# A change to a kernel

A Trainium2 kernel in raw Bass. Each change is traced through the code before it is run; then its result is given, and at the end why.

## The inputs

From the reference program:

~~~python
kernel_name = 'mk_sandwich_d1_jaxref_r4_087db0'
_drawn_inputs = setup_inputs
def setup_inputs(seed: int=0):
    np.random.seed(seed)
    _w = jnp.asarray
    def _L0_attn_setup():
        import jax, jax.numpy as jnp
        import numpy as np
        N_EMBED = 512
        N_HEAD = 16
        HEAD_DIM = N_EMBED // N_HEAD
        def _rotate(x):
            x1, x2 = jnp.split(x, 2, axis=-1)
            return jnp.concatenate((-x2, x1), axis=-1)
        key = jax.random.key(seed)
        k1, k2, k3 = jax.random.split(key, 3)
        B, T = (2, 512)
        x = jax.random.normal(k1, (B, T, N_EMBED), dtype=jnp.float32)
        w_attn = jax.random.normal(k2, ((N_HEAD + 2) * HEAD_DIM, N_EMBED), dtype=jnp.float32) * 0.02
        w_out = jax.random.normal(k3, (N_EMBED, N_EMBED), dtype=jnp.float32) * 0.02
        return {'x': x, 'w_attn': w_attn, 'w_out': w_out}
    _L0_attn_in = _L0_attn_setup()
    def _L0_ffn_setup():
        import jax, jax.numpy as jnp
        import numpy as np
        key = jax.random.key(seed)
        k1, k2, k3, k4 = jax.random.split(key, 4)
        B, S, D_IN, D_OUT = (4, 1024, 512, 512)
        x = jax.random.normal(k1, (B, S, D_IN), dtype=jnp.float32)
        weight = jax.random.normal(k2, (D_OUT, D_IN), dtype=jnp.float32) * 0.02
        scale_weight = jax.random.uniform(k3, (D_OUT,), dtype=jnp.float32, minval=0.5, maxval=1.5)
        bias = jax.random.normal(k4, (D_OUT,), dtype=jnp.float32) * 0.02
        return {'x': x, 'weight': weight, 'scale_weight': scale_weight, 'bias': bias}
    _L0_ffn_in = _L0_ffn_setup()
    _d = {'L0_attn_x': _L0_attn_in['x'], 'L0_attn_w_attn': _L0_attn_in['w_attn'], 'L0_attn_w_out': _L0_attn_in['w_out'], 'L0_ffn_weight': _L0_ffn_in['weight'], 'L0_ffn_scale_weight': _L0_ffn_in['scale_weight'], 'L0_ffn_bias': _L0_ffn_in['bias']}
    _x0 = _d['L0_attn_x']
    _d['L0_attn_x'] = jax.random.normal(jax.random.fold_in(jax.random.key(seed), 1), (1, 2048, 512), dtype=_x0.dtype)
    del _x0
    return _d
def setup_inputs(seed=0):
    import zlib
    import numpy as np
    out = dict(_drawn_inputs(seed))
    spreads = {}
    factors = {}
    for name, (base, spread) in spreads.items():
        noise = np.random.default_rng([zlib.crc32(name.encode()), seed]).standard_normal(out[name].shape)
        drawn = base * np.exp(spread * noise) if base else spread * noise
        out[name] = jnp.asarray(drawn.astype(out[name].dtype))
    for name, factor in factors.items():
        out[name] = (out[name] * factor).astype(out[name].dtype)
    return out
~~~

## The kernel

This version passes the check below. Parts that the changes do not touch are left out, as marked.

~~~python
from contextlib import ExitStack
import concourse.bass as bass
from concourse import mybir
F32 = mybir.dt.float32
F32R = mybir.dt.float32r
ALU = mybir.AluOpType
ACT = mybir.ActivationFunctionType
AX = mybir.AxisListType
P = 128
T = 2048
E = 512
D = 32
H = E // D
QKV = E + 2 * D
KE = E // P
TILES = T // P
QB = 512
NQB = T // QB
UT = QB // P
HG = P // D
NG = NQB * H // HG
KC = T // P
KB = T // QB
QROWS = 3 * D
MROW = QROWS
AROWS = QROWS + 2
SCALE = float(D) ** -0.5
EPS = 1e-5
PV_LAG = 4
PRING = 8
MAXUNITS = HG * UT * KB // 2
MAX_PLAN = [0, 1, 2, 4, 1, 3, 2, 4, 2, 4, 2, 4, 2, 1, 0, 0]
assert sum(MAX_PLAN) == MAXUNITS and len(MAX_PLAN) == KC
TAKE_STEP = PV_LAG
TURN_STEP = KC - 2
FILLS = 3
def build(nc, x, w_qkv_t, w_out_t, w_ffn_t, ffn_scale, ffn_bias, cos, sin, eye, out):
    x_t = x.rearrange("b (t p) e -> p (b t) e", p=P)
    out_t = out.rearrange("b (t p) e -> p (b t) e", p=P)
    with ExitStack() as ctx:
        def sb(name, shape, dt=F32):
            return ctx.enter_context(nc.sbuf_tensor(name, shape, dt))
        def psum(name, shape):
# ... lines 44 to 101 stand in the diff
        den_ps = psum("den_ps", [P, QB])
# ... lines 103 to 117 stand in the diff
        rotated = sem("rotated")
        q_turned = sem("q_turned")
        hi_taken = sem("hi_taken")
        lo_taken = sem("lo_taken")
        q_filled = [[sem(f"q_filled{b}_{h}") for h in range(HG)] for b in range(2)]
# ... lines 123 to 130 left out
        exp_done = sem("exp_done")
        pv_done = sem("pv_done")
        pairs_summed = sem("pairs_summed")
        den_done = sem("den_done")
# ... lines 135 to 164 stand in the diff
        def span(eng, first, last, end, body, start=0):
            first = max(first, start)
            for i in range(start, first):
                body(i)
            if end - last > first:
                with eng.Fori(first, end - last) as i:
                    body(i)
            for i in range(max(first, end - last), end):
# ... lines 173 to 178 stand in the diff
            return not isinstance(tile, int) or 0 <= tile < TILES
        block = ctx.enter_context(nc.Block())
        @block.sync
        def _(sp):
            def load_x(t, u):
                sp.dma_start(x_in[:, u, :], x_t[:, bass.ds(t, 1), :]).then_inc(x_loaded[u], 16)
# ... lines 185 to 191 stand in the diff
                for u in range(4):
# ... lines 193 to 199 stand in the diff
            def fill(g, b):
                for h in range(HG):
                    rows = slice(h * D, (h + 1) * D)
                    for at, part in enumerate((q_hi, q_hi, q_lo)):
                        sp.dma_start(q_op[at * D:(at + 1) * D, b, h, :].bitcast(F32),
                                     part[rows, bass.ds(g, 1), :]).then_inc(q_filled[b][h], 16)
            def fill_max(g, b):
                sp.wait_ge(neg_taken, g + 1)
                sp.dma_start(q_op[MROW:MROW + 2, b, :, :].rearrange("r h (u q) -> r (h u) q", u=UT).bitcast(F32),
                             neg_t[:].bitcast(F32)).then_inc(m_filled, 16)
            sp.wait_ge(hi_taken, 2 * UT)
            sp.wait_ge(lo_taken, 2 * UT)
            fill(0, 0)
            fill_max(0, 0)
            def turn(j):
                for b in range(2):
                    g = 2 * j + b
                    if isinstance(g, int) and g == 0:
                        sp.wait_ge(hi_taken, 2 * TILES)
                        sp.wait_ge(lo_taken, 2 * TILES)
                    if isinstance(g, int) and g + 1 == NG:
                        break
                    wait(sp, qk_done, HG * KC * g)
# ... lines 223 to 254 stand in the diff
                for i in range(KC):
                    n = j * KC + i
                    wait(pool, exp_done, 2 * HG * (n + 1))
                    wait(pool, den_done, n - 1)
# ... lines 259 to 264 stand in the diff
                    s = 4 * j + u
                    if has(s - 1):
                        t, r = s - 1, (u - 1) % 4
                        pool.wait_ge(y_normed, t + 1)
                        pool.wait_ge(xe_loaded[r], 16 * ((j if r < 3 else j - 1) + 1))
                        wait(pool, xl2_ready, t - 3)
                        wait(pool, o_ready, t - 3)
                        nc.gpsimd.tensor_tensor(x1[:, r, :], xe_in[:, r, :], yn[:, (u - 1) % 2, :],
# ... lines 273 to 285 stand in the diff
                    if has(t + 1):
# ... lines 287 to 293 stand in the diff
                                             ACT.Copy).then_inc(v_taken, 1)
                    if has(t - 1):
                        act.wait_ge(q_turned, t)
                        nc.scalar.activation(q_hi[q_part(t - 1, (u - 1) % 4)].bitcast(F32R),
                                             o_ps[:].rearrange("p (q n) -> p q n", q=KE), ACT.Copy).then_inc(hi_taken, 1)
# ... lines 299 to 324 stand in the diff
                    for h in range(HG):
                        act.wait_ge(qk_done, HG * n + h + 1)
                        if h == 0:
                            wait(act, pv_done, n - PRING + 1)
                            wait(act, pairs_summed, j * KC + (i // 2 - PRING // 2 + 1))
                        nc.scalar.activation(probs[:, i % PRING, h * QB:(h + 1) * QB], s_ps[:, h % 2, :],
                                             ACT.Exp, scale=SCALE).then_inc(exp_done, 1)
                    if c == TURN_STEP and not (isinstance(j, int) and 2 * j + b + 1 == NG):
# ... lines 333 to 389 stand in the diff
                            nc.vector.tensor_tensor(
# ... lines 391 to 418 stand in the diff
                    dve.wait_ge(mx_done, n + 1)
                    nc.vector.tensor_reduce(max_part[:, k // 2, k % 2:k % 2 + 1], mx_ps[:, k % 2, :], AX.X,
                                            ALU.max).then_inc(mx_reduced, 1)
            def negate(g):
                n = HG * UT
                dve.wait_ge(mx_reduced, (g + 1) * MAXUNITS)
                wait(dve, neg_turned, g)
                nc.vector.tensor_reduce(neg_max[:], max_part[:], AX.X, ALU.max, negate=True).then_inc(neg_ready, 1)
                dve.wait_ge(neg_ready, g + 1)
                nc.vector.tensor_copy(neg_parts[:, 0:n].bitcast(F32R), neg_max[:]).then_inc(neg_split, 1)
                dve.wait_ge(neg_split, 2 * g + 1)
                nc.vector.tensor_tensor(neg_parts[:, n:2 * n].bitcast(F32R), neg_max[:], neg_parts[:, 0:n],
# ... lines 431 to 443 stand in the diff
                for b in range(2):
                    g = 2 * j + b
                    more = not (isinstance(g, int) and g + 1 == NG)
                    before = not (isinstance(g, int) and g == 0)
                    first = 0
                    for c in range(KC):
# ... lines 450 to 452 left out
                            if MAX_PLAN[c] and first == MAXUNITS:
                                negate(g + 1)
                        if c == TAKE_STEP and before:
# ... lines 456 to 512 stand in the diff
            def turn_tile(dst, src):
# ... lines 514 to 521 stand in the diff
                    if has(t + 1):
                        v = (u + 1) % 4
                        pe.wait_ge(normed, t + 2)
                        wait(pe, xT_ready, t)
                        turn_tile(s_ps[:, v % 2, :], xln[:, v, :]).then_inc(x_turned, 1)
                    if has(t):
# ... lines 528 to 537 stand in the diff
                        pe.wait_ge(rotated, 2 * t)
                        wait(pe, lo_taken, 2 * t - 2)
                        turn_tile(o_ps[:], q_rot[:, v, :])
                        nc.tensor.transpose(den_ps[0:QROWS, 0:P], k3[:, v, :], ident[:]).then_inc(q_turned, 1)
            span(pe, 1, 2, NQB + 1, slots_a, start=-1)
            def max_unit(g, b, k, fills):
                h, u, keys = k // (2 * UT), k // 2 % UT, k % 2 * 2 * QB
                if k % (2 * UT) == 0:
                    pe.wait_ge(q_filled[b][h], 16 * FILLS * fills)
                wait(pe, mx_reduced, g * MAXUNITS + k - 1)
                for half in range(2):
                    mm = nc.tensor.matmul(mx_ps[:, k % 2, half * QB:(half + 1) * QB],
                                          q_op[0:QROWS, b, h, u * P:(u + 1) * P],
                                          k_op[0:QROWS, keys + half * QB:keys + (half + 1) * QB],
                                          start=True, stop=True)
                mm.then_inc(mx_done, 1)
            def turn_max(g):
                pe.wait_ge(neg_split, 2 * (g + 1))
                nc.tensor.transpose(mx_ps[0:2 * HG * UT, 0, 0:P], neg_parts[:], ident[:]).then_inc(neg_turned, 1)
            def scores(n, b, c, h):
                wait(pe, exp_done, HG * n + h - 1)
                nc.tensor.matmul(s_ps[:, h % 2, :], k_op[:, c * P:(c + 1) * P], q_op[:, b, h, :],
                                 start=True, stop=True).then_inc(qk_done, 1)
            def weighted_sum(n, c):
                pe.wait_ge(exp_done, HG * (n + 1))
                for h in range(HG):
                    last = nc.tensor.matmul(o_ps[h * D:(h + 1) * D, :], v_sb[:, c, :],
                                            probs[:, c % PRING, h * QB:(h + 1) * QB],
                                            start=(c == 0), stop=(c == KC - 1))
                last.then_inc(pv_done, 1)
            def total(n, i):
                pe.wait_ge(pairs_summed, n + 1)
                for h in range(HG):
                    last = nc.tensor.matmul(den_ps[h * D:(h + 1) * D, :], ones[:],
                                            pair_sum[:, i % 2, h * QB:(h + 1) * QB],
                                            start=(i == 0), stop=(i == KC // 2 - 1))
                last.then_inc(den_done, 1)
            def lagged(g, c):
                if c == 0:
                    wait(pe, o_taken, g)
                weighted_sum(g * KC + c, c)
            def lagged_total(g, c):
                if c % 2:
                    if c == 1:
                        wait(pe, den_taken, g)
                    total(g * (KC // 2) + c // 2, c // 2)
            pe.wait_ge(const_set, 3)
            pe.wait_ge(lo_taken, 2 * TILES)
            pe.wait_ge(hi_taken, 2 * TILES)
# ... lines 587 to 589 left out
            def turn(j):
                for b in range(2):
# ... lines 592 to 595 left out
                    for c in range(KC):
# ... lines 597 to 602 left out
                        else:
                            late = (g - 1, KC + c - PV_LAG) if not (isinstance(g, int) and g == 0) else None
# ... lines 605 to 607 left out
                        n = g * KC + c
# ... lines 609 to 622 left out
                        unit()
                        assert not units
            span(pe, 1, 1, PAIRS, turn)
# ... lines 626 to 633 stand in the diff
                    if has(s - 3):
                        t = s - 3
                        pe.wait_ge(xl2_ready, t + 1)
# ... lines 637 to 655 stand in the diff
    import numpy as np
    import concourse.bacc as bacc
    from concourse.bass_utils import run_bass_kernel_spmd
    pos = (10000.0 ** ((-2.0 * np.arange(0, D, 2) - 1.0) / D)).astype(np.float32)
# ... lines 660 to 662 left out
    def by_tile(a):
        return np.ascontiguousarray(a.reshape(TILES, P, D).transpose(1, 0, 2))
    arrays = {
        "x": np.ascontiguousarray(inputs["L0_attn_x"]),
        "w_qkv_t": np.ascontiguousarray(np.asarray(inputs["L0_attn_w_attn"]).T),
        "w_out_t": np.ascontiguousarray(np.asarray(inputs["L0_attn_w_out"]).T),
# ... lines 669 to 681 left out
~~~

## The check

Each version is built for the chip and then run in the instruction-level simulator with its race detector on. The run must end, and the outputs must be finite and agree with the reference within bounds. A version can fail by a data race, a semaphore race, a deadlock, NaN or inf, wrong values, a read of memory that it has not written, or a refusal by the build. The simulator fills memory that was never written with NaN and refuses most reads of bytes that still belong to an earlier tile.

## Change 1, to the kernel above

~~~diff
--- before.py
+++ after.py
@@ -44,58 +44,66 @@
             return ctx.enter_context(nc.psum_tensor(name, shape, F32))
         def sem(name):
             return ctx.enter_context(nc.semaphore(name))
-        wout = sb("wout", [P, KE, E])
+        bias_b = sb("bias_b", [P, E])
+        wout_hi = sb("wout_hi", [P, KE, E], F32R)
+        wout_lo = sb("wout_lo", [P, KE, E], F32R)
         wffn = sb("wffn", [P, KE, E])
-        bias_b = sb("bias_b", [P, E])
-        scale_b = sb("scale_b", [P, E])
-        cos_sb = sb("cos_sb", [P, TILES, D])
-        sin_sb = sb("sin_sb", [P, TILES, D])
         ident = sb("ident", [P, P])
         ones = sb("ones", [P, D])
         eps = sb("eps", [P, 1])
         q_hi = sb("q_hi", [P, NG, QB])
         q_lo = sb("q_lo", [P, NG, QB])
-        att = q_hi
+        att_hi, att_lo = q_hi, q_lo
         k_op = sb("k_op", [AROWS, T], F32R)
-        q_op = sb("q_op", [AROWS, 2, HG, QB], F32R)
         v_sb = sb("v_sb", [P, KC, D])
-        probs = sb("probs", [P, PRING, HG * QB])
-        pair_sum = sb("pair_sum", [P, 2, HG * QB])
-        wqkv = pair_sum[:].rearrange("p b n -> p (b n)")[:, 0:KE * QKV].rearrange("p (k n) -> p k n", k=KE)
+        neg_parts = sb("neg_parts", [P, 2 * HG * UT])
+        neg_t = sb("neg_t", [2 * HG * UT, P], F32R)
         max_part = sb("max_part", [P, HG * UT, KB // 2])
         neg_max = sb("neg_max", [P, HG * UT])
-        neg_parts = sb("neg_parts", [P, 2 * HG * UT])
-        neg_t = sb("neg_t", [2 * HG * UT, P], F32R)
         o_sb = sb("o_sb", [P, QB])
         den_sb = sb("den_sb", [P, QB])
         rden = sb("rden", [P, QB])
-        def room(slot, n, size=E):
-            return probs[:, slot, 0:n * size].rearrange("p (n e) -> p n e", n=n)
-        x_in = room(0, 4)
-        xln = room(2, 4)
-        xT = room(3, 2)
-        q_rot = probs[:, 3, 2 * E:4 * E].rearrange("p (n e) -> p n e", n=2)
-        rot_a = room(4, 1, E + D)[:, 0, :]
-        rot_b = probs[:, 4, 1024:1024 + E + D]
-        k3 = probs[:, 5, 0:2 * QROWS].rearrange("p (n e) -> p n e", n=2)
-        xe_in = room(0, 4)
-        x1 = room(1, 4)
-        yn = probs[:, 2, 0:2 * E].rearrange("p (n e) -> p n e", n=2)
-        xl2 = probs[:, 2, 2 * E:4 * E].rearrange("p (n e) -> p n e", n=2)
-        x2T = probs[:, 3, 0:2 * E].rearrange("p (n e) -> p n e", n=2)
-        zb = probs[:, 3, 2 * E:4 * E].rearrange("p (n e) -> p n e", n=2)
-        att_t = room(4, 4)
-        zn = probs[:, 5, 0:2 * E].rearrange("p (n e) -> p n e", n=2)
-        o_t = probs[:, 5, 2 * E:4 * E].rearrange("p (n e) -> p n e", n=2)
-        st_a = sb("st_a", [P, 4, 6])
-        mv_a = sb("mv_a", [P, 4, 2])
-        sd_a = sb("sd_a", [P, 4])
-        rs_a = sb("rs_a", [P, 4])
-        st_e = sb("st_e", [P, 3, 6])
-        mv_e = sb("mv_e", [P, 3, 2, 2])
-        sd_e = sb("sd_e", [P, 3, 2])
-        rs_e = sb("rs_e", [P, 3, 2])
-        nm_e = sb("nm_e", [P, 2])
+        st = sb("st", [P, 4, 4, 6])
+        mv = sb("mv", [P, 4, 4, 2])
+        sd = sb("sd", [P, 4, 4])
+        rs = sb("rs", [P, 4, 4])
+        nm = sb("nm", [P, 4, 4])
+        with ExitStack() as scope:
+            def sc(name, shape, dt=F32):
+                return scope.enter_context(nc.sbuf_tensor(name, shape, dt))
+            wffn_hi = sc("wffn_hi", [P, KE, E], F32R)
+            x2T_hi = sc("x2T_hi", [P, 2, E], F32R)
+            x2T_lo = sc("x2T_lo", [P, 2, E], F32R)
+            att_t = sc("att_t", [P, 4, 2, E], F32R)
+            xe_in = sc("xe_in", [P, 4, E])
+            wffn_lo = sc("wffn_lo", [P, KE, E], F32R)
+            x1 = sc("x1", [P, 4, E])
+            yn = sc("yn", [P, 2, E])
+            xl2 = sc("xl2", [P, 2, E])
+            zb = sc("zb", [P, 2, E])
+            zn = sc("zn", [P, 2, E])
+            o_t = sc("o_t", [P, 4, E])
+        q_op = sb("q_op", [AROWS, 2, HG, QB], F32R)
+        with ExitStack() as scope:
+            def sa(name, shape, dt=F32):
+                return scope.enter_context(nc.sbuf_tensor(name, shape, dt))
+            x_in = sa("x_in", [P, 4, E])
+            xln = sa("xln", [P, 4, E])
+            xT_hi = sa("xT_hi", [P, 2, E], F32R)
+            xT_lo = sa("xT_lo", [P, 2, E], F32R)
+            q_rot = sa("q_rot", [P, 2, E])
+            k3 = sa("k3", [P, 2, QROWS])
+            rot_a = sa("rot_a", [P, 2, E + D])
+            rot_b = sa("rot_b", [P, 2, E + D])
+            wqkv = sa("wqkv", [P, KE, QKV])
+            wqkv_hi = sa("wqkv_hi", [P, KE, QKV], F32R)
+            wqkv_lo = sa("wqkv_lo", [P, KE, QKV], F32R)
+            wout = sa("wout", [P, KE, E])
+            scale_b = sa("scale_b", [P, E])
+            cos_sb = sa("cos_sb", [P, TILES, D])
+            sin_sb = sa("sin_sb", [P, TILES, D])
+        probs = sb("probs", [P, PRING, HG * QB])
+        pair_sum = sb("pair_sum", [P, 2, HG * QB])
         s_ps = psum("s_ps", [P, 2, QB])
         mx_ps = psum("mx_ps", [P, 2, 2 * QB])
         o_ps = psum("o_ps", [P, QB])
@@ -103,15 +111,20 @@
         w_loaded = sem("w_loaded")
         t_loaded = sem("t_loaded")
         e_loaded = sem("e_loaded")
+        wout_loaded = sem("wout_loaded")
         x_loaded = [sem(f"x_loaded{u}") for u in range(4)]
         const_set = sem("const_set")
         scaled = sem("scaled")
+        w_split = sem("w_split")
+        wout_split = sem("wout_split")
         inverse_a = sem("inverse_a")
+        coef_a = sem("coef_a")
         products = sem("products")
         stats_a = sem("stats_a")
         std_a = sem("std_a")
         normed = sem("normed")
         x_turned = sem("x_turned")
+        xT_hi_ready = sem("xT_hi_ready")
         xT_ready = sem("xT_ready")
         qkv_done = sem("qkv_done")
         v_taken = sem("v_taken")
@@ -135,30 +148,27 @@
         o_taken = sem("o_taken")
         den_taken = sem("den_taken")
         den_inv = sem("den_inv")
+        att_whole = sem("att_whole")
         att_ready = sem("att_ready")
         xe_loaded = [sem(f"xe_loaded{i}") for i in range(4)]
         att_loaded = [sem(f"att_loaded{i}") for i in range(4)]
         y_done = sem("y_done")
-        y_stat = sem("y_stat")
-        y_std = sem("y_std")
-        y_inv = sem("y_inv")
-        y_coef = sem("y_coef")
+        stat_e = [sem(f"stat_e{n}") for n in range(3)]
+        std_e = [sem(f"std_e{n}") for n in range(3)]
+        inverse_e = [sem(f"inverse_e{n}") for n in range(3)]
+        coef_e = [sem(f"coef_e{n}") for n in range(3)]
         y_normed = sem("y_normed")
         x1_ready = sem("x1_ready")
-        x1_stat = sem("x1_stat")
-        x1_std = sem("x1_std")
-        x1_coef = sem("x1_coef")
         xl2_ready = sem("xl2_ready")
         x2_turned = sem("x2_turned")
+        x2T_hi_ready = sem("x2T_hi_ready")
         x2T_ready = sem("x2T_ready")
         z_done = sem("z_done")
         z_biased = sem("z_biased")
-        z_stat = sem("z_stat")
-        z_std = sem("z_std")
-        z_coef = sem("z_coef")
         zn_ready = sem("zn_ready")
         o_ready = sem("o_ready")
-        stored = [sem("stored0"), sem("stored1")]
+        wffn_split = sem("wffn_split")
+        stored = [sem(f"stored{i}") for i in range(4)]
         def wait(eng, s, n):
             if not isinstance(n, int) or n > 0:
                 eng.wait_ge(s, n)
@@ -173,6 +183,7 @@
                 body(i)
         PAIRS = NG // 2
         SLOT_CHUNKS = NQB + 1
+        TAIL = PRING // 2
         def q_part(t, u):
             return (slice(None), bass.ds(t - u, HG), slice(u * P, (u + 1) * P))
         def has(tile):
@@ -185,7 +196,7 @@
             for u in range(4):
                 load_x(u, u)
             sp.dma_start(ident[:], eye).then_inc(t_loaded, 16)
-            sp.dma_start(wqkv, w_qkv_t.rearrange("(k p) n -> p k n", p=P)).then_inc(w_loaded, 16)
+            sp.dma_start(wqkv[:], w_qkv_t.rearrange("(k p) n -> p k n", p=P)).then_inc(w_loaded, 16)
             sp.dma_start(cos_sb[:], cos).then_inc(t_loaded, 16)
             sp.dma_start(sin_sb[:], sin).then_inc(t_loaded, 16)
             def reload(j):
@@ -193,7 +204,7 @@
                     sp.wait_ge(normed, 4 * j + u - 3)
                     load_x(4 * j + u, u)
             span(sp, 2, 0, NQB, reload, start=1)
-            sp.dma_start(wout[:], w_out_t.rearrange("(k p) n -> p k n", p=P)).then_inc(e_loaded, 16)
+            sp.dma_start(wout[:], w_out_t.rearrange("(k p) n -> p k n", p=P)).then_inc(wout_loaded, 16)
             sp.dma_start(wffn[:], w_ffn_t.rearrange("(k p) n -> p k n", p=P)).then_inc(e_loaded, 16)
             sp.dma_start(scale_b[:], ffn_scale.partition_broadcast(P)).then_inc(e_loaded, 16)
             sp.dma_start(bias_b[:], ffn_bias.partition_broadcast(P)).then_inc(e_loaded, 16)
@@ -223,32 +234,46 @@
                     fill(g + 1, 1 - b)
                     fill_max(g + 1, 1 - b)
             span(sp, 1, 1, PAIRS, turn)
-            sp.wait_ge(att_ready, NG)
-            sp.wait_ge(pv_done, NG * KC)
-            sp.wait_ge(pairs_summed, NG * KC // 2)
+            sp.wait_ge(pv_done, NG * KC - TAIL)
+            sp.wait_ge(pairs_summed, (NG * KC - TAIL) // 2)
             def slots(j):
                 for u in range(4):
                     s = 4 * j + u
                     if has(s):
+                        if u == 0:
+                            sp.wait_ge(att_ready, 2 * HG * (j + 1))
+                        wait(sp, y_done, s - 3)
+                        for at, part in enumerate((att_hi, att_lo)):
+                            sp.dma_start(att_t[:, u, at, :].rearrange("p (q n) -> p q n", q=KE).bitcast(F32),
+                                         part[:, bass.ds(4 * j, 4), u * P:(u + 1) * P]).then_inc(att_loaded[u], 16)
                         wait(sp, x1_ready, s - 3)
-                        wait(sp, y_done, s - 3)
                         sp.dma_start(xe_in[:, u, :], x_t[:, bass.ds(s, 1), :]).then_inc(xe_loaded[u], 16)
-                        src = att[:, bass.ds(4 * j, 4), u * P:(u + 1) * P]
-                        sp.dma_start(att_t[:, u, :].rearrange("p (q n) -> p q n", q=KE), src).then_inc(att_loaded[u], 16)
-                    if has(s - 4):
-                        sp.wait_ge(o_ready, s - 3)
-                        sp.dma_start(out_t[:, bass.ds(s - 4, 1), :], o_t[:, u % 2, :]).then_inc(stored[u % 2], 16)
-            span(sp, 1, 1, SLOT_CHUNKS, slots)
+                    if has(s - 8):
+                        sp.wait_ge(o_ready, s - 7)
+                        sp.dma_start(out_t[:, bass.ds(s - 8, 1), :], o_t[:, u, :]).then_inc(stored[u], 16)
+            span(sp, 2, 2, SLOT_CHUNKS + 1, slots)
             for s in stored:
-                sp.wait_ge(s, 16 * TILES // 2)
+                sp.wait_ge(s, 16 * TILES // 4)
         @block.gpsimd
         def _(pool):
             nc.gpsimd.memset(ones[:], 1.0).then_inc(const_set, 1)
             nc.gpsimd.memset(eps[:], EPS).then_inc(const_set, 1)
             pool.wait_ge(const_set, 2)
             nc.gpsimd.memset(k_op[MROW:MROW + 2, :].bitcast(F32), 1.0).then_inc(const_set, 1)
-            pool.wait_ge(e_loaded, 64)
-            pool.wait_ge(const_set, 3)
+            def slots_a(j):
+                for u in range(4):
+                    t = 4 * j + u
+                    v = u % 2
+                    pool.wait_ge(products, 3 * t + 3)
+                    wait(pool, q_turned, t - 1)
+                    nc.gpsimd.tensor_tensor(q_rot[:, v, :], rot_a[:, v, 0:E], rot_b[:, v, 0:E],
+                                            ALU.add).then_inc(rotated, 1)
+                    nc.gpsimd.tensor_tensor(k3[:, v, :].rearrange("p (n d) -> p n d", n=3),
+                                            rot_a[:, v, E:E + D].unsqueeze(1).to_broadcast([P, 3, D]),
+                                            rot_b[:, v, E:E + D].unsqueeze(1).to_broadcast([P, 3, D]),
+                                            ALU.add).then_inc(rotated, 1)
+            span(pool, 1, 0, NQB, slots_a)
+            pool.wait_ge(e_loaded, 48)
             for k in range(KE):
                 nc.gpsimd.tensor_tensor(wffn[:, k, :], wffn[:, k, :], scale_b[:], ALU.mult).then_inc(scaled, 1)
             def turn(j):
@@ -259,6 +284,8 @@
                     c = 2 * i % PRING
                     nc.gpsimd.tensor_tensor(pair_sum[:, i % 2, :], probs[:, c, :], probs[:, c + 1, :],
                                             ALU.add).then_inc(pairs_summed, 1)
+            pool.wait_ge(wout_split, 2)
+            pool.wait_ge(q_turned, TILES)
             span(pool, 1, 1, PAIRS, turn)
             def slots(j):
                 for u in range(4):
@@ -273,13 +300,22 @@
                                                 ALU.add).then_inc(x1_ready, 1)
                     if has(s - 4):
                         pool.wait_ge(zn_ready, s - 3)
-                        wait(pool, stored[u % 2], 16 * (2 * j - 2 + u // 2))
-                        nc.gpsimd.tensor_tensor(o_t[:, u % 2, :], x1[:, u, :], zn[:, u % 2, :],
+                        wait(pool, stored[u], 16 * (j - 1))
+                        nc.gpsimd.tensor_tensor(o_t[:, u, :], x1[:, u, :], zn[:, u % 2, :],
                                                 ALU.add).then_inc(o_ready, 1)
             span(pool, 1, 1, SLOT_CHUNKS, slots)
         @block.scalar
         def _(act):
             act.wait_ge(const_set, 3)
+            def split_hi(hi, whole, done):
+                nc.scalar.activation(hi[:], whole[:], ACT.Copy).then_inc(done, 1)
+            def standard(k, slot, stat, done, n):
+                act.wait_ge(stat, n)
+                nc.scalar.activation(sd[:, k, slot:slot + 1], mv[:, k, slot, 1:2], ACT.Sqrt,
+                                     bias=eps[:, 0:1]).then_inc(done, 1)
+            def normed_to(dst, src, k, slot, done):
+                nc.scalar.activation(dst, src, ACT.Identity, bias=nm[:, k, slot:slot + 1],
+                                     scale=rs[:, k, slot:slot + 1]).then_inc(done, 1)
             def slots_a(j):
                 for u in range(4):
                     t = 4 * j + u
@@ -287,7 +323,15 @@
                         v = (u + 1) % 2
                         act.wait_ge(x_turned, t + 2)
                         wait(act, qkv_done, t)
-                        nc.scalar.activation(xT[:, v, :], s_ps[:, v, :], ACT.Copy).then_inc(xT_ready, 1)
+                        nc.scalar.activation(xT_hi[:, v, :], s_ps[:, v, :], ACT.Copy).then_inc(xT_hi_ready, 1)
+                    if has(t + 3):
+                        v = (u + 3) % 4
+                        act.wait_ge(coef_a, t + 4)
+                        wait(act, x_turned, t)
+                        normed_to(xln[:, v, :], x_in[:, v, :], 0, v, normed)
+                    if isinstance(t, int) and t == -1:
+                        act.wait_ge(w_loaded, 16)
+                        split_hi(wqkv_hi, wqkv, w_split)
                     if has(t):
                         act.wait_ge(qkv_done, t + 1)
                         nc.scalar.activation(v_sb[:, bass.ds(t, 1), :], mx_ps[:, u % 2, E + D:QKV].unsqueeze(1),
@@ -299,26 +343,36 @@
                         nc.scalar.activation(k_op[0:QROWS, bass.ds((t - 1) * P, P)],
                                              den_ps[0:QROWS, 0:P], ACT.Copy).then_inc(hi_taken, 1)
                     if has(t + 4):
-                        act.wait_ge(stats_a, t + 5)
-                        nc.scalar.activation(sd_a[:, u:u + 1], mv_a[:, u, 1:2], ACT.Sqrt,
-                                             bias=eps[:, 0:1]).then_inc(std_a, 1)
+                        standard(0, u, stats_a, std_a, t + 5)
             span(act, 1, 2, NQB + 1, slots_a, start=-1)
+            act.wait_ge(wout_loaded, 16)
+            split_hi(wout_hi, wout, wout_split)
             act.wait_ge(lo_taken, 2 * TILES)
             act.wait_ge(q_turned, TILES)
+            act.wait_ge(wout_split, 2)
+            act.wait_ge(scaled, KE)
             def take_max(g):
                 act.wait_ge(neg_turned, g + 1)
                 wait(act, m_filled, 16 * g)
                 nc.scalar.activation(neg_t[:], mx_ps[0:2 * HG * UT, 0, 0:P], ACT.Copy).then_inc(neg_taken, 1)
             def take(g):
                 act.wait_ge(pv_done, (g + 1) * KC)
-                wait(act, att_ready, g)
+                wait(act, att_whole, g)
                 nc.scalar.activation(o_sb[:], o_ps[:], ACT.Copy).then_inc(o_taken, 1)
                 act.wait_ge(den_done, (g + 1) * KC // 2)
                 nc.scalar.activation(den_sb[:], den_ps[:], ACT.Copy).then_inc(den_taken, 1)
             take_max(0)
+            def round_att(g):
+                act.wait_ge(att_whole, g + 1)
+                nc.scalar.activation(att_hi[:, bass.ds(g, 1), :].bitcast(F32R), o_sb[:].unsqueeze(1),
+                                     ACT.Copy).then_inc(att_ready, 1)
             def turn(j):
                 for i in range(2 * KC):
                     b, c = divmod(i, KC)
+                    if isinstance(j, int) and j == PAIRS - 1 and b == 1 and c == 1:
+                        split_hi(wffn_hi, wffn, wffn_split)
+                    if c == TAKE_STEP + 2 and not (isinstance(j, int) and j == 0 and b == 0):
+                        round_att(2 * j + b - 1)
                     if c == TAKE_STEP and not (isinstance(j, int) and j == 0 and b == 0):
                         take(2 * j + b - 1)
                     n = j * 2 * KC + i
@@ -333,57 +387,73 @@
                         take_max(2 * j + b + 1)
             span(act, 1, 1, PAIRS, turn)
             take(NG - 1)
-            def std(stat, done, k, t, r):
-                act.wait_ge(stat, t + 1)
-                nc.scalar.activation(sd_e[:, k, r:r + 1], mv_e[:, k, r, 1:2], ACT.Sqrt,
-                                     bias=eps[:, 0:1]).then_inc(done, 1)
+            round_att(NG - 1)
             def slots(j):
                 for u in range(4):
                     s = 4 * j + u
                     if has(s - 1):
-                        std(y_stat, y_std, 0, s - 1, (u - 1) % 2)
+                        standard(1, (u - 1) % 4, stat_e[0], std_e[0], s)
                     if has(s - 2):
-                        std(x1_stat, x1_std, 1, s - 2, u % 2)
+                        standard(2, (u - 2) % 4, stat_e[1], std_e[1], s - 1)
                     if has(s - 3):
+                        r = (u - 3) % 2
                         act.wait_ge(x2_turned, s - 2)
                         wait(act, z_done, s - 4)
-                        nc.scalar.activation(x2T[:, (u - 3) % 2, :], s_ps[:, (u - 3) % 2, :],
-                                             ACT.Copy).then_inc(x2T_ready, 1)
+                        nc.scalar.activation(x2T_hi[:, r, :], s_ps[:, r, :], ACT.Copy).then_inc(x2T_hi_ready, 1)
+                    if has(s - 1):
+                        r = (u - 1) % 2
+                        act.wait_ge(coef_e[0], s)
+                        wait(act, x1_ready, s - 2)
+                        normed_to(yn[:, r, :], mx_ps[:, r, 0:E], 1, (u - 1) % 4, y_normed)
+                    if has(s - 2):
+                        act.wait_ge(coef_e[1], s - 1)
+                        wait(act, x2_turned, s - 3)
+                        normed_to(xl2[:, u % 2, :], x1[:, (u - 2) % 4, :], 2, (u - 2) % 4, xl2_ready)
                     if has(s - 4):
-                        std(z_stat, z_std, 2, s - 4, u % 2)
-                    if has(s - 1):
-                        act.wait_ge(y_coef, s)
-                        wait(act, x1_ready, s - 2)
-                        nc.scalar.activation(yn[:, (u - 1) % 2, :], mx_ps[:, (u - 1) % 2, 0:E], ACT.Identity,
-                                             bias=nm_e[:, (u - 1) % 2:(u - 1) % 2 + 1],
-                                             scale=rs_e[:, 0, (u - 1) % 2:(u - 1) % 2 + 1]).then_inc(y_normed, 1)
+                        standard(3, u, stat_e[2], std_e[2], s - 3)
+                        act.wait_ge(coef_e[2], s - 3)
+                        wait(act, o_ready, s - 4)
+                        normed_to(zn[:, u % 2, :], zb[:, u % 2, :], 3, u, zn_ready)
             span(act, 1, 1, SLOT_CHUNKS, slots)
         @block.vector
         def _(dve):
+            def split_lo(lo, whole, hi, done):
+                nc.vector.tensor_tensor(lo, whole, hi.bitcast(F32), ALU.subtract).then_inc(done, 1)
+            def statistics(k, slot, src, stat):
+                nc.vector.bn_stats(st[:, k, slot, :], src)
+                nc.vector.drain()
+                nc.vector.bn_aggr(mv[:, k, slot, :], st[:, k, slot, :]).then_inc(stat, 1)
+            def coefficients(k, slot, std, inverse, coef, n):
+                dve.wait_ge(std, n)
+                nc.vector.reciprocal(rs[:, k, slot:slot + 1], sd[:, k, slot:slot + 1]).then_inc(inverse, 1)
+                dve.wait_ge(inverse, n)
+                nc.vector.tensor_scalar(nm[:, k, slot:slot + 1], mv[:, k, slot, 0:1], rs[:, k, slot:slot + 1], -1.0,
+                                        ALU.mult, ALU.mult).then_inc(coef, 1)
             def slots_a(j):
                 for u in range(4):
                     t = 4 * j + u
                     if has(t + 3):
-                        v = (u + 3) % 4
-                        dve.wait_ge(std_a, t + 4)
-                        nc.vector.reciprocal(rs_a[:, v:v + 1], sd_a[:, v:v + 1]).then_inc(inverse_a, 1)
-                        dve.wait_ge(inverse_a, t + 4)
-                        wait(dve, x_turned, t)
-                        nc.vector.tensor_scalar(xln[:, v, :], x_in[:, v, :], mv_a[:, v, 0:1], rs_a[:, v:v + 1],
-                                                ALU.subtract, ALU.mult).then_inc(normed, 1)
+                        coefficients(0, (u + 3) % 4, std_a, inverse_a, coef_a, t + 4)
+                    if has(t + 1):
+                        v = (u + 1) % 2
+                        dve.wait_ge(xT_hi_ready, t + 2)
+                        split_lo(xT_lo[:, v, :], s_ps[:, v, :], xT_hi[:, v, :], xT_ready)
+                    if isinstance(t, int) and t == -1:
+                        dve.wait_ge(w_split, 1)
+                        split_lo(wqkv_lo[:], wqkv[:], wqkv_hi[:], w_split)
                     if has(t):
-                        n = H + 1
+                        n, v = H + 1, u % 2
                         src = mx_ps[:, u % 2, 0:E + D]
                         halves = src.rearrange("p (h two d) -> p h two d", two=2, d=D // 2)
-                        rb = rot_b.rearrange("p (h two d) -> p h two d", two=2, d=D // 2)
+                        rb = rot_b[:, v, :].rearrange("p (h two d) -> p h two d", two=2, d=D // 2)
                         cs = cos_sb[:, bass.ds(t, 1), :].to_broadcast([P, n, D])
                         sn = sin_sb[:, bass.ds(t, 1), :]
                         if isinstance(t, int) and t == 0:
                             dve.wait_ge(t_loaded, 48)
                         dve.wait_ge(qkv_done, t + 1)
                         dve.wait_ge(v_taken, t + 1)
-                        wait(dve, rotated, 2 * t)
-                        nc.vector.tensor_tensor(rot_a.rearrange("p (h d) -> p h d", d=D),
+                        wait(dve, rotated, 2 * t - 2)
+                        nc.vector.tensor_tensor(rot_a[:, v, :].rearrange("p (h d) -> p h d", d=D),
                                                 src.rearrange("p (h d) -> p h d", d=D), cs,
                                                 ALU.mult).then_inc(products, 1)
                         for half in range(2):
@@ -391,28 +461,20 @@
                                 rb[:, :, half, :], halves[:, :, 1 - half, :],
                                 sn[:, :, half * D // 2:(half + 1) * D // 2].to_broadcast([P, n, D // 2]),
                                 ALU.mult).then_inc(products, 1)
-                        dve.wait_ge(products, 3 * t + 3)
-                        wait(dve, q_turned, t - 1)
-                        nc.vector.tensor_tensor(q_rot[:, u % 2, :], rot_a[:, 0:E], rot_b[:, 0:E],
-                                                ALU.add).then_inc(rotated, 1)
-                        nc.vector.tensor_tensor(k3[:, u % 2, :].rearrange("p (n d) -> p n d", n=3),
-                                                rot_a[:, E:E + D].unsqueeze(1).to_broadcast([P, 3, D]),
-                                                rot_b[:, E:E + D].unsqueeze(1).to_broadcast([P, 3, D]),
-                                                ALU.add).then_inc(rotated, 1)
                     if has(t + 4):
                         dve.wait_ge(x_loaded[u], 16 * (j + 2))
-                        nc.vector.bn_stats(st_a[:, u, :], x_in[:, u, :])
-                        nc.vector.drain()
-                        nc.vector.bn_aggr(mv_a[:, u, :], st_a[:, u, :]).then_inc(stats_a, 1)
+                        wait(dve, coef_a, t + 1)
+                        wait(dve, normed, t + 1)
+                        statistics(0, u, x_in[:, u, :], stats_a)
                     if has(t - 1):
                         dve.wait_ge(hi_taken, 2 * t)
                         at = q_part(t - 1, (u - 1) % 4)
-                        nc.vector.tensor_tensor(q_lo[at].bitcast(F32R), o_ps[:].rearrange("p (q n) -> p q n", q=KE),
-                                                q_hi[at], ALU.subtract).then_inc(lo_taken, 1)
+                        split_lo(q_lo[at].bitcast(F32R), o_ps[:].rearrange("p (q n) -> p q n", q=KE), q_hi[at], lo_taken)
                         kl = k_op[D:2 * D, bass.ds((t - 1) * P, P)]
-                        nc.vector.tensor_tensor(kl, den_ps[D:2 * D, 0:P], kl.bitcast(F32),
-                                                ALU.subtract).then_inc(lo_taken, 1)
+                        split_lo(kl, den_ps[D:2 * D, 0:P], kl, lo_taken)
             span(dve, 1, 2, NQB + 1, slots_a, start=-1)
+            dve.wait_ge(wout_split, 1)
+            split_lo(wout_lo[:], wout[:], wout_hi[:], wout_split)
             def reduce_units(g, first, count):
                 for k in range(first, first + count):
                     n = g * MAXUNITS + k
@@ -431,13 +493,16 @@
                                         ALU.subtract).then_inc(neg_split, 1)
             def invert(g):
                 dve.wait_ge(den_taken, g + 1)
-                wait(dve, att_ready, g)
+                wait(dve, att_whole, g)
                 nc.vector.reciprocal(rden[:], den_sb[:]).then_inc(den_inv, 1)
             def finish(g):
                 dve.wait_ge(den_inv, g + 1)
                 dve.wait_ge(o_taken, g + 1)
-                nc.vector.tensor_tensor(att[:, bass.ds(g, 1), :], o_sb[:].unsqueeze(1), rden[:].unsqueeze(1),
-                                        ALU.mult).then_inc(att_ready, 1)
+                nc.vector.tensor_tensor(o_sb[:], o_sb[:], rden[:], ALU.mult).then_inc(att_whole, 1)
+            def finish_lo(g):
+                dve.wait_ge(att_ready, 2 * g + 1)
+                at = (slice(None), bass.ds(g, 1), slice(None))
+                split_lo(att_lo[at].bitcast(F32R), o_sb[:].unsqueeze(1), att_hi[at], att_ready)
             reduce_units(0, 0, MAXUNITS)
             negate(0)
             def turn(j):
@@ -456,57 +521,41 @@
                             invert(g - 1)
                         if c == TAKE_STEP + 1 and before:
                             finish(g - 1)
+                        if c == TAKE_STEP + 2 and before:
+                            finish_lo(g - 1)
             span(dve, 1, 1, PAIRS, turn)
+            dve.wait_ge(wffn_split, 1)
+            dve.wait_ge(pv_done, NG * KC - TAIL)
+            dve.wait_ge(pairs_summed, (NG * KC - TAIL) // 2)
+            split_lo(wffn_lo[:], wffn[:], wffn_hi[:], wffn_split)
             invert(NG - 1)
             finish(NG - 1)
-            def stats(src, k, r, stat, t):
-                nc.vector.bn_stats(st_e[:, k, :], src)
-                nc.vector.drain()
-                nc.vector.bn_aggr(mv_e[:, k, r, :], st_e[:, k, :]).then_inc(stat, 1)
-            def coef(k, r, done, coefs, t):
-                dve.wait_ge(done, t + 1)
-                nc.vector.reciprocal(rs_e[:, k, r:r + 1], sd_e[:, k, r:r + 1]).then_inc(coefs, 1)
+            finish_lo(NG - 1)
             def slots(j):
                 for u in range(4):
                     s = 4 * j + u
                     if has(s - 1):
-                        t, r = s - 1, (u - 1) % 2
-                        dve.wait_ge(y_done, t + 1)
-                        wait(dve, y_normed, t - 1)
-                        stats(mx_ps[:, r, 0:E], 0, r, y_stat, t)
+                        dve.wait_ge(y_done, s)
+                        statistics(1, (u - 1) % 4, mx_ps[:, (u - 1) % 2, 0:E], stat_e[0])
                     if has(s - 2):
-                        t, r = s - 2, u % 2
-                        dve.wait_ge(x1_ready, t + 1)
-                        wait(dve, xl2_ready, t - 1)
-                        stats(x1[:, (u - 2) % 4, :], 1, r, x1_stat, t)
+                        dve.wait_ge(x1_ready, s - 1)
+                        statistics(2, (u - 2) % 4, x1[:, (u - 2) % 4, :], stat_e[1])
+                    if has(s - 1):
+                        coefficients(1, (u - 1) % 4, std_e[0], inverse_e[0], coef_e[0], s)
+                    if has(s - 2):
+                        coefficients(2, (u - 2) % 4, std_e[1], inverse_e[1], coef_e[1], s - 1)
+                    if has(s - 3):
+                        r = (u - 3) % 2
+                        dve.wait_ge(x2T_hi_ready, s - 2)
+                        split_lo(x2T_lo[:, r, :], s_ps[:, r, :], x2T_hi[:, r, :], x2T_ready)
                     if has(s - 4):
-                        t, r = s - 4, u % 2
-                        dve.wait_ge(z_done, t + 1)
-                        wait(dve, zn_ready, t)
-                        nc.vector.tensor_tensor(zb[:, r, :], mx_ps[:, r, E:2 * E], bias_b[:], ALU.add).then_inc(z_biased, 1)
-                        dve.wait_ge(z_biased, t + 1)
-                        stats(zb[:, r, :], 2, r, z_stat, t)
-                    if has(s - 1):
-                        t, r = s - 1, (u - 1) % 2
-                        dve.wait_ge(y_std, t + 1)
-                        nc.vector.reciprocal(rs_e[:, 0, r:r + 1], sd_e[:, 0, r:r + 1]).then_inc(y_inv, 1)
-                        dve.wait_ge(y_inv, t + 1)
-                        nc.vector.tensor_scalar(nm_e[:, r:r + 1], mv_e[:, 0, r, 0:1], rs_e[:, 0, r:r + 1], -1.0,
-                                                ALU.mult, ALU.mult).then_inc(y_coef, 1)
-                    if has(s - 2):
-                        t, r = s - 2, u % 2
-                        coef(1, r, x1_std, x1_coef, t)
-                        dve.wait_ge(x1_coef, t + 1)
-                        wait(dve, x2_turned, t - 1)
-                        nc.vector.tensor_scalar(xl2[:, r, :], x1[:, (u - 2) % 4, :], mv_e[:, 1, r, 0:1],
-                                                rs_e[:, 1, r:r + 1], ALU.subtract, ALU.mult).then_inc(xl2_ready, 1)
-                    if has(s - 4):
-                        t, r = s - 4, u % 2
-                        coef(2, r, z_std, z_coef, t)
-                        dve.wait_ge(z_coef, t + 1)
-                        wait(dve, o_ready, t)
-                        nc.vector.tensor_scalar(zn[:, r, :], zb[:, r, :], mv_e[:, 2, r, 0:1],
-                                                rs_e[:, 2, r:r + 1], ALU.subtract, ALU.mult).then_inc(zn_ready, 1)
+                        dve.wait_ge(z_done, s - 3)
+                        wait(dve, zn_ready, s - 4)
+                        nc.vector.tensor_tensor(zb[:, u % 2, :], mx_ps[:, u % 2, E:2 * E], bias_b[:],
+                                                ALU.add).then_inc(z_biased, 1)
+                        dve.wait_ge(z_biased, s - 3)
+                        statistics(3, u, zb[:, u % 2, :], stat_e[2])
+                        coefficients(3, u, std_e[2], inverse_e[2], coef_e[2], s - 3)
             span(dve, 1, 1, SLOT_CHUNKS, slots)
         @block.tensor
         def _(pe):
@@ -514,8 +563,15 @@
                 for k in range(KE):
                     last = nc.tensor.transpose(dst[:, k * P:(k + 1) * P], src[:, k * P:(k + 1) * P], ident[:])
                 return last
+            def product(dst, lhs, rhs):
+                for k in range(KE):
+                    for n, (a, b) in enumerate(((0, 0), (0, 1), (1, 0))):
+                        last = nc.tensor.matmul(dst, lhs(a, k), rhs(b, k), start=(k == 0 and n == 0),
+                                                stop=(k == KE - 1 and n == 2))
+                return last
+            def block_k(parts, *at):
+                return lambda part, k: parts[part][(slice(None), *at, slice(k * P, (k + 1) * P))]
             pe.wait_ge(t_loaded, 48)
-            pe.wait_ge(w_loaded, 16)
             def slots_a(j):
                 for u in range(4):
                     t = 4 * j + u
@@ -528,10 +584,11 @@
                         pe.wait_ge(xT_ready, t + 1)
                         wait(pe, rotated, 2 * t - 2)
                         wait(pe, v_taken, t - 1)
+                        if isinstance(t, int) and t == 0:
+                            pe.wait_ge(w_split, 2)
                         for cols in (slice(0, E), slice(E, QKV)):
-                            for k in range(KE):
-                                last = nc.tensor.matmul(mx_ps[:, u % 2, cols], xT[:, u % 2, k * P:(k + 1) * P],
-                                                        wqkv[:, k, cols], start=(k == 0), stop=(k == KE - 1))
+                            last = product(mx_ps[:, u % 2, cols], block_k((xT_hi, xT_lo), u % 2),
+                                           lambda part, k: (wqkv_hi, wqkv_lo)[part][:, k, cols])
                         last.then_inc(qkv_done, 1)
                     if has(t - 1):
                         v = (u - 1) % 2
@@ -626,8 +683,7 @@
             for c in range(KC - PV_LAG, KC):
                 lagged(NG - 1, c)
                 lagged_total(NG - 1, c)
-            pe.wait_ge(scaled, KE)
-            pe.wait_ge(e_loaded, 64)
+            pe.wait_ge(wout_split, 2)
             def slots(j):
                 for u in range(4):
                     s = 4 * j + u
@@ -637,19 +693,20 @@
                         wait(pe, x2T_ready, t - 1)
                         turn_tile(s_ps[:, (u - 3) % 2, :], xl2[:, (u - 3) % 2, :]).then_inc(x2_turned, 1)
                     if has(s):
-                        pe.wait_ge(att_loaded[u], 16 * (j + 1))
+                        pe.wait_ge(att_loaded[u], 32 * (j + 1))
                         wait(pe, y_normed, s - 1)
-                        for k in range(KE):
-                            last = nc.tensor.matmul(mx_ps[:, u % 2, 0:E], att_t[:, u, k * P:(k + 1) * P],
-                                                    wout[:, k, :], start=(k == 0), stop=(k == KE - 1))
+                        last = product(mx_ps[:, u % 2, 0:E],
+                                       lambda part, k: att_t[:, u, part, k * P:(k + 1) * P],
+                                       lambda part, k: (wout_hi, wout_lo)[part][:, k, :])
                         last.then_inc(y_done, 1)
                     if has(s - 3):
                         t, r = s - 3, (u - 3) % 2
                         pe.wait_ge(x2T_ready, t + 1)
                         wait(pe, z_biased, t - 1)
-                        for k in range(KE):
-                            last = nc.tensor.matmul(mx_ps[:, r, E:2 * E], x2T[:, r, k * P:(k + 1) * P],
-                                                    wffn[:, k, :], start=(k == 0), stop=(k == KE - 1))
+                        if isinstance(t, int) and t == 0:
+                            pe.wait_ge(wffn_split, 2)
+                        last = product(mx_ps[:, r, E:2 * E], block_k((x2T_hi, x2T_lo), r),
+                                       lambda part, k: (wffn_hi, wffn_lo)[part][:, k, :])
                         last.then_inc(z_done, 1)
             span(pe, 1, 1, SLOT_CHUNKS, slots)
 def kernel(**inputs):
~~~

### Trace

1. Hunks in order.
 - Allocation: the views of `probs` become tensors in two closed scopes. `wffn_hi`…`o_t` lie under `q_op`, `probs`. `x_in`…`sin_sb` lie under `probs`, `pair_sum`. New hi/lo halves of wout, wffn, wqkv, xT, x2T, att.
 - Semaphores: `wout_loaded`, `w_split`, `wout_split`, `coef_a`, `xT_hi_ready`, `att_whole`, `stat_e`…`coef_e`, `x2T_hi_ready`, `wffn_split`, four `stored`.
 - SP: separate wout load; tail loads start at `pv_done` NG*KC - TAIL; stores lag 8 slots.
 - Pool: `slots_a` takes the rotary adds; `o_t` has four slots.
 - Act: normalisation, hi splits, `round_att`.
 - DVE: lo splits, `statistics`, `coefficients`; `finish` works in place in `o_sb`, then `finish_lo`.
 - PE: three-term `product`, new split waits.

2. Space in bytes per partition. Fixed part: bias 2048, wout_hi/lo and wffn 24576, ident 512, ones 128, eps about 32, q_hi/q_lo 65536, k_op 8192, v_sb 2048, neg/max 832, o/den/rden 6144, statistics 704: about 110752. Overlaid part: q_op 16384 + probs 65536 + pair_sum 16384 = 98304. Scope one ends at 81920; scope two, from 16384, ends at 96512. The total is about 209056 against about 208 KiB, so it fits.

3. Offsets from q_op's base, in KiB: probs slot k is 16+8k to 24+8k. Scope one: wffn_hi 0–8, x2T 8–16, att_t 16–32, xe_in 32–40, wffn_lo 40–48, x1 48–56, yn 56–60, xl2 60–64, zb 64–68, zn 68–72, o_t 72–80. PSUM remains s_ps 2, mx_ps 4, o_ps 1, den_ps 1 banks.

4. Phase A start. Can it block? DVE at t=-4 takes tile 0's statistics, Act `standard`, DVE at t=-3 `coefficients`, Act at t=-3 `normed_to`. PE at t=-1 needs `normed` 1. Act at t=-1 waits `x_turned` 1, then `coef_a` 3; DVE issues tile 2's coefficients at t=-1 before `dve.wait_ge(xT_hi_ready, t + 2)`. `w_split` is 1 from Act, 2 from DVE, and PE at t=0 waits for 2. No cycle. Last trip, t=16: only tile 15's q and k conversion remains, with `q_turned` 16.

5. Phase A reuse. xT_hi of tile t+1 waits `qkv_done` t, and xT_lo follows through `xT_hi_ready`. s_ps is rewritten after `xT_ready` t. rot_a/rot_b have two slots and wait `rotated` 2t-2, so tile t-2 has been read. q_rot waits `q_turned` t-1. The four statistics slots are guarded by `wait(dve, coef_a, t + 1)` and `wait(dve, normed, t + 1)`. GpSimd operands are all SBUF. PSUM banks: DVE reads mx_ps after `v_taken`, and s_ps after Act's read.

6. Phase A to attention. probs overwrites x_in through wqkv_lo: Act holds `lo_taken` 32, `q_turned` 16, `wout_split` 2 and `scaled` 4 before the first exp. pair_sum overwrites wout, scale_b, cos and sin: Pool waits `wout_split` 2 and `q_turned` 16, and then `exp_done`, which comes behind Act's wait for `scaled` 4 and so covers its own scaling. These overlays are covered.

7. wffn_hi over q_op bank b=0, written by Act at group 15, c=1. Act has already passed `qk_done` for chunk 0 of group 15, so PE's group 14 scores are complete; MATMULs finish in program order by the Trainium skill's TensorE page. No fill for group 16 exists. This is ordered.

8. o_sb is now used three times per group: `finish(g)` writes the quotient in place (`att_whole` g+1), `round_att(g)` reads it on Act (`att_ready` 2g+1), and `finish_lo(g)` reads it on DVE (`split_lo(att_lo[at].bitcast(F32R), o_sb[:].unsqueeze(1), att_hi[at], att_ready)`, `att_ready` 2g+2). The next writer is Act's `take(g+1)`, with `wait(act, att_whole, g)` in terms of its own g. For take(15) that wait is `att_whole` 15, reached by finish(14), which precedes finish_lo(14). What else keeps take(15) behind finish_lo(14)?

9. Middle trip first, take(7). finish_lo(6) is in group 7 at c=6. MAX_PLAN sums to 32 at c=13, so DVE then runs negate(8). PE's `turn_max` waits `neg_split`, and Act at c=14 of group 7 does take_max(8) on `neg_turned` 9. take(7) comes at group 8, c=4. The chain DVE negate, PE, Act happens to protect it.

10. Last trip. In group 15, `more` is false: no units and no negate; Act's `c == TURN_STEP` branch is excluded for group 15. After finish_lo(14), DVE increments only `att_ready` to 30 before its tail. Waiters on `att_ready` are DVE's finish_lo and SP's slots; SP's slots feed nothing that take(15) awaits.

11. take(15) itself: Act needs `pv_done` 256 (PE), whose weighted sums need `exp_done` and `o_taken`; the totals need `pairs_summed` (Pool) and `den_taken`. None needs DVE after finish(14). round_att(14) is Act's own read; its increment releases finish_lo(14) but nothing reports back. A delayed DVE could read o_sb while `nc.scalar.activation(o_sb[:], o_ps[:], ACT.Copy)` writes group 15's numerator. The gap is about ten chunks, so values would normally be right, but no printed edge orders the two. Some PE lines in the loop are omitted and cannot be judged.

12. Is `att_ready` itself ambiguous? round_att(15) waits `att_whole` 16, from finish(15) after finish_lo(14) on DVE, so increments alternate and each wait has one meaning.

13. Tail. `pv_done` 252 and `pairs_summed` 126 free probs slots 0–3, exactly att_t, xe_in, wffn_lo. x1 through o_t in slots 4–7 are written after `y_done`, behind all sums. Stores: o_t[u] of tile s-4 waits `stored[u]` 16*(j-1), so tile s-8 is out; SP's slot s needs only `x1_ready` s-3, which precedes it. bias_b is ordered by Pool's `e_loaded` 48, `scaled`, then `wffn_split`. No cycle appears.

14. Weighing: the capacity, overlays, tail and numerics (three products of rounded halves) hold. One access pair stands out: DVE's read of o_sb in finish_lo(14) against Act's write in take(15). The old wait, on the last reader's semaphore, now names an earlier event, and the protective max chain ends with the last group. The race detector should be expected to report it as unordered memory access.

Verdict before the run: it fails with a data race (chance of passing: 17 in 100).

### Result

The version failed with a data race.

~~~text
RaceCondition: Single-core race (core 0)
WRITE(o_sb) without proper synchronization with prior op READ(o_sb) which is DVE instruction #767, but this WRITE is only synchronized with DVE instructions through #766.
Prior Instruction I-3820 : DVE TensorTensor wait:S[att_ready]>=29 out=[dt.float32r@q_lo_set+7168:[[8192, 128], [1, 512]]] in=[dt.float32@o_sb_set:[[512, 128], [1, 512]], dt.float32@q_hi_set+7168:[[8192, 128], [1, 512]]] op=AluOpType.subtract  update:S[att_ready]++1
Current Instruction I-2589 : ACT Activation wait:S[att_whole]>=15 out=[dt.float32@o_sb_set:[[512, 128], [1, 512]]] in=[dt.float32@o_ps_set:[[512, 128], [1, 512]], 0, 1, 0] func=ActivationFunctionType.Copy  update:S[o_taken]++1
~~~

## Trying a fix

Step 11 found it. DVE #767, waiting `att_ready` 29, is finish_lo(14) reading `o_sb`; the Act write at `att_whole` 15 is take(15), ordered only through DVE #766. The repair must make `take` wait for finish_lo(g-1), which raises `att_ready` to 2g.

~~~diff
--- before.py
+++ after.py
@@ -358,5 +358,5 @@
             def take(g):
                 act.wait_ge(pv_done, (g + 1) * KC)
-                wait(act, att_whole, g)
+                wait(act, att_ready, 2 * g)
                 nc.scalar.activation(o_sb[:], o_ps[:], ACT.Copy).then_inc(o_taken, 1)
                 act.wait_ge(den_done, (g + 1) * KC // 2)
~~~

For take(15) the wait becomes `att_ready` 30, the increment of finish_lo(14); it also implies finish(14) and invert(14), so `den_sb` stays covered. Act issues round_att(g-1) before take(g), and DVE's finish_lo(g-1) needs nothing from take(g), so no cycle arises. Later increments of `att_ready` come behind take(g), so the count stays unambiguous. The remaining risk is a tail fault that the first report hid; the slot waits and overlays recounted there look ordered. Chance of passing: 85 in 100.

The patched version passed the check.

The pass confirms that `take` now waits for the last reader, and the write of `o_sb` is ordered for all groups; the patched version was not run on a chip. The patch cures the fault: it gives up no part of the change and adds no more order than the pair needs. The other hunks were run only together and are not proven one by one.

## Why change 1 failed

A rewrite by another engine must be ordered after the last reader is done, through that reader's own increment or through a chain of waits that starts behind it. For `take(15)` the failing version had neither: its wait named `finish(14)`, and the message counts DVE only through #766. Before the change, `finish` was both the last reader of `o_sb` and the one that raised `att_ready`, and `take` waited for that semaphore. The Trainium skill's overview calls unsynchronised concurrent access a real hazard, so a chip gives no guarantee; DVE would have to lag about ten chunks for damage.

The trace in hindsight. The verdict was right. Steps 8 to 11 decided it, and they hold: `att_whole` is raised before `finish_lo` reads `o_sb`, the `negate` chain covers the middle groups, and group 15 has no such chain.

Step 13 is wrong in "SP's slot s needs only `x1_ready` s-3": it also waits `att_ready` when u is 0, `y_done` s-3 and, for the store, `o_ready` s-7. These are all earlier events, so its finding of no cycle stands.

Step 6 is incomplete: the last 256 bytes of `wqkv_lo` lie under `pair_sum`, not `probs`. Pool's wait for `q_turned` 16 orders them too, since PE's products come before those transposes.

Step 11 set aside the omitted lines of PE's loop; they did not change the finding. The patched version differs from the failing one only in the wait of `take`, so the overlays, the tail's early loads and the store lag passed the simulator with it.

To carry over. When a change adds a later reader to a buffer, see that the next writer is ordered behind that reader, most directly by waiting for its increment, and check the last loop trip, where an indirect order through other engines may be switched off.
